# A change to a kernel

A Trainium2 kernel in Tile. Each change is traced through the code before it is run; then its result is given, and at the end why.

## The inputs

From the reference program:

~~~python
kernel_name = 'mk_adj_preln_d1_adj_768_5037e4'
def setup_inputs(seed: int = 0):
    np.random.seed(seed)
    _w = jnp.asarray
    def _rec_inputs():
        import jax
        import jax.numpy as jnp
        _gk = jax.random.key(seed)
        x = -0.001003 + 1 * jax.random.normal(jax.random.fold_in(_gk, 1), (64, 256, 768), jnp.float32)
        _a = jax.random.bernoulli(jax.random.fold_in(_gk, 2), 0.015625, (64, 256, 256))
        adj = _a.astype(jnp.int32)
        return x, adj
    x, adj = _rec_inputs()
    def _L0_gnn_setup():
        import jax, jax.numpy as jnp
        import numpy as np
        B, L, H = (8, 256, 768)
        R = 128
        NUM_REL = 80
        NUM_BASE = NUM_REL // 2
        key = jax.random.key(seed)
        ks = jax.random.split(key, 12)
        s = 0.02
        E = jax.random.normal(ks[3], (NUM_REL, R), jnp.float32) * s
        E = E.at[0].set(0.0)
        return {'hidden_states': jax.random.normal(ks[0], (B, L, H), jnp.float32), 'heads': jax.random.randint(ks[1], (B, L, L), 0, 2), 'rels': jax.random.randint(ks[2], (B, L, L), 0, NUM_BASE), 'E': E, 'Wadj': jax.random.normal(ks[4], (H, H), jnp.float32) * s, 'badj': jnp.zeros((H,), jnp.float32), 'Wrev': jax.random.normal(ks[5], (H, H), jnp.float32) * s, 'brev': jnp.zeros((H,), jnp.float32), 'Wself': jax.random.normal(ks[6], (H, H), jnp.float32) * s, 'bself': jnp.zeros((H,), jnp.float32), 'Wr': jax.random.normal(ks[7], (H, R), jnp.float32) * s, 'br': jnp.zeros((H,), jnp.float32), 'Wrr': jax.random.normal(ks[8], (H, R), jnp.float32) * s, 'brr': jnp.zeros((H,), jnp.float32)}
    _L0_gnn_all = _L0_gnn_setup()
    _L0_gnn_in = {k: v for k, v in _L0_gnn_all.items() if k in ('E', 'Wadj', 'badj', 'Wrev', 'brev', 'Wself', 'bself', 'Wr', 'br', 'Wrr', 'brr', )}
    del _L0_gnn_all
    return {
        "x": x,
        "adj": adj,
        "L0_gnn_E": _L0_gnn_in["E"],
        "L0_gnn_Wadj": _L0_gnn_in["Wadj"],
        "L0_gnn_badj": _L0_gnn_in["badj"],
        "L0_gnn_Wrev": _L0_gnn_in["Wrev"],
        "L0_gnn_brev": _L0_gnn_in["brev"],
        "L0_gnn_Wself": _L0_gnn_in["Wself"],
        "L0_gnn_bself": _L0_gnn_in["bself"],
        "L0_gnn_Wr": _L0_gnn_in["Wr"],
        "L0_gnn_br": _L0_gnn_in["br"],
        "L0_gnn_Wrr": _L0_gnn_in["Wrr"],
        "L0_gnn_brr": _L0_gnn_in["brr"],
    }
~~~

## The kernel

This version passes the check below. Parts that the changes do not touch are left out, as marked.

~~~python
from contextlib import ExitStack
import concourse.bass as bass
import concourse.tile as tile
from concourse import mybir
from concourse.bass import ts
from concourse.masks import make_identity
from concourse._compat import with_exitstack
F32 = mybir.dt.float32
F32R = mybir.dt.float32r
BF16 = mybir.dt.bfloat16
I32 = mybir.dt.int32
AF = mybir.ActivationFunctionType
ALU = mybir.AluOpType
AX = mybir.AxisListType
# ... lines 15 to 22 stand in the diff
    9: ("a0+a2", "+20"),
    15: ("b1+b2", "+11"),
    10: ("b2-a1", "+22 -11"),
    11: ("a1", "-12 +22 +10"),
    2: ("a2+b2", "+21 -01 -22"),
    3: ("a1+b1", "+12 -02 -11"),
    8: ("a1+b0+b1", "+02 -10"),
    6: ("a0+a2+b2", "+01 -20"),
    4: ("b2", "+21 -11 -20"),
    14: ("a0+a1+b0+b1", "-02"),
    12: ("a0+a2+b0+b2", "-01"),
    13: ("a0", "-00 +20 +02"),
    1: ("b0", "-00 +10 +01"),
}
LEFT1 = {
    "b0+b1": ("b0", ALU.add, "b1", "t0"),
    "b2-a1": ("b2", ALU.subtract, "a1", "t1"),
    "a1+b1": ("a1", ALU.add, "b1", "t2"),
    "a1+b0+b1": ("a1+b1", ALU.add, "b0", "b0"),
    "a0+a1+b0+b1": ("a0", ALU.add, "a1+b0+b1", "b1"),
    "a2+b2": ("a2", ALU.add, "b2", "a2"),
}
LEFT2 = {
    "a0+a2": ("a0", ALU.add, "a2", "a0"),
    "a1+a2": ("a1", ALU.add, "a2", "a1"),
    "a0+a2+b2": ("a0+a2", ALU.add, "b2", "a2"),
    "b1+b2": ("b1", ALU.add, "b2", "b1"),
    "a0+a2+b0+b2": ("b0", ALU.add, "a0+a2+b2", "a0+a2"),
# ... lines 51 to 64 stand in the diff
    (9, "x", None, ((1, 0, 0),)),
    (15, "u", None, None),
    (7, "v", None, ((1, 0, 1, 2),)),
    (6, "x", None, ((1, 0, 1),)),
    (15, "u", None, ((1, 1, 1, 2),)),
    (4, "t", None, None),
    (12, "x", 4, ((-1, 1, 1),)),
    (4, "t", None, ((-1, 0, 1), (1, 1, 1))),
# ... lines 73 to 80 stand in the diff
    tc: tile.TileContext,
    x: bass.AP,
    x_t: bass.AP,
    adj: bass.AP,
    e_t: bass.AP,
    wadj_t: bass.AP,
    wrev_t: bass.AP,
    wself_t: bass.AP,
    wr_t: bass.AP,
    wrr_t: bass.AP,
    bias: bass.AP,
    out: bass.AP,
):
    nc = tc.nc
    B, L, H = x.shape
    NREL = e_t.shape[1]
    NBASE = NREL // 2
    C = L // P
    F = H // P
    HO = H // 2
    NB = H // 3
    NROW = 5
    x_v = x.rearrange("b (c p) d -> b p c d", p=P)
    xt_v = x_t.rearrange("b (f p) i -> b p f i", p=P)
    adj_v = adj.rearrange("b (c p) s j -> b p c s j", p=P)
    out_v = out.rearrange("b (c p) d -> b p c d", p=P)
    const = ctx.enter_context(tc.tile_pool(name="const", bufs=1))
    ident = const.tile([P, P], F32, name="ident")
    make_identity(nc, ident)
    ones = const.tile([P, 1], F32, name="ones")
    nc.vector.memset(ones, 1.0)
    half = const.tile([P, C], F32, name="half")
    nc.vector.memset(half, -0.5)
# ... lines 114 to 160 stand in the diff
            work = pool2.tile([P, sum(sizes.values())], F32, tag="X", name="rows_work")
            wr = pool2.tile([P, 2, H], F32, tag="Xs", name="rows_wr")
            at = 0
            for n, size in sizes.items():
                R[n] = work[:, at : at + size]
                at += size
            for k in range(2):
                R[f"wr{k}"] = wr[:, k, :]
            nc.gpsimd.memset(work[:, : at - NREL], 0.0)
            R["full"] = R["full"].rearrange("p (k n) -> p k n", n=NB)
# ... lines 171 to 175 left out
            for q in range(4):
                nc.sync.dma_start(brow[q * 32 : q * 32 + NROW, :], bias)
        def prepare_rows():
            eT, brow, pick = (R[n] for n in ("eT", "brow", "pick"))
            wr = R["wr0"], R["wr1"]
            for k, at in ((0, 1), (1, NBASE + 1)):
                to = pick[:, k, :].rearrange("p (q r) -> p q r", q=4)[:, :, 3 + k]
                nc.scalar.activation(to, eT[:, at : at + 1].to_broadcast([P, 4]), AF.Copy)
            for n in range(2):
                pr = ps2.tile([P, 512], F32, tag="pa", name=f"pr{n}")
                for k in range(2):
                    nc.tensor.matmul(pr[:, :HO], pick[:, k, :], wr[k][:, ts(n, HO)], start=(k == 0), stop=(k == 1))
# ... lines 188 to 194 stand in the diff
                    if of == c and minus is None:
                        nc.scalar.activation(full[at, k, :], brow[at, ts(plus, NB)], AF.Copy)
                    elif of == c and plus is None:
                        nc.scalar.activation(full[at, k, :], brow[at, ts(minus, NB)], AF.Copy, scale=-1.0)
                    elif of == c:
                        nc.gpsimd.tensor_tensor(
                            full[at, k, :], brow[at, ts(plus, NB)], brow[at, ts(minus, NB)], op=ALU.subtract
                        )
            nc.scalar.activation(hi, full, AF.Copy)
            nc.gpsimd.tensor_tensor(rows, full, hi.bitcast(F32), op=ALU.subtract)
            for q in (0, 2):
                at = slice(q * 32, (q + 1) * 32)
                nc.scalar.activation(rows[at], hi[at].bitcast(F32), AF.Copy)
# ... lines 208 to 254 stand in the diff
            nc.vector.tensor_scalar(t[:, :, 0:2], t[:, :, 3:5], 0.0, None, op0=ALU.is_gt)
            nc.vector.tensor_scalar(v[:, :, RDEG : RRDEG + 1], t[:, :, 3:5], 1.0, None, op0=ALU.max)
            nc.vector.reciprocal(v[:, :, RDEG : RRDEG + 1], v[:, :, RDEG : RRDEG + 1])
            to = v.rearrange("p c (k r) -> p c k r", k=2)[:, :, :, :NROW]
            nc.vector.tensor_copy(to, t.unsqueeze(2).to_broadcast([P, C, 2, NROW]))
        def spread(b):
            s = S[b]
            v = cols[b % 2]
            pt = ps1.tile([P, P], F32, tag="pt", name=f"pt_{b}")
# ... lines 264 to 297 stand in the diff
            s = S[b]
# ... lines 299 to 313 stand in the diff
            k = 0
            for c in range(C):
                for part in range(2):
                    nc.tensor.matmul(
                        pa, hilo[:, part, c, ts(f, P)], s["a"][:, c, :, :].rearrange("p s i -> p (s i)"),
                        start=(k == 0), stop=(k == 2 * C - 1),
                    )
                    k += 1
            nc.vector.tensor_mul(
                s["X"][:, f, :, :].rearrange("p s i -> p (s i)"), pa, s["row"][:, 2:4, :].rearrange("p s i -> p (s i)")
            )
        def combine_left(b, name, eng=None):
            L = S[b]["L"]
            x, op, y, home = {**LEFT1, **LEFT2}[name]
            if home in L:
                L[name] = L[home]
# ... lines 330 to 407 stand in the diff
            pf = ps1.tile([P, P], F32, tag="pt", name="pf")
# ... lines 409 to 555 stand in the diff
            nc.vector.memset(cols[i], 0.0)
# ... lines 557 to 565 stand in the diff
        pool1 = sub.enter_context(tc.tile_pool(name="g1", bufs=1))
        psum = sub.enter_context(tc.tile_pool(name="gp", bufs=2, space=bass.MemoryType.PSUM))
        w_sb = [pool1.tile([P, F, H], F32, name=f"g_w{i}") for i in range(3)]
        for t, src in zip(w_sb, (wadj_t, wrev_t, wself_t)):
            nc.sync.dma_start(t, src.rearrange("(f p) o -> p f o", p=P))
        brow = pool1.tile([NROW, H], F32, name="g_brow")
        nc.sync.dma_start(brow, bias)
        eT = pool1.tile([P, NREL], F32, name="g_eT")
        nc.sync.dma_start(eT, e_t)
        wide = pool1.tile([P, P], F32, name="g_ones")
        nc.vector.memset(wide, 1.0)
        ew = pool1.tile([NREL, 2, H], F32, name="g_ew")
        for s, src in enumerate((wr_t, wrr_t)):
            w = pool1.tile([P, H], F32, name=f"g_wr{s}")
            nc.sync.dma_start(w, src)
            for n in range(2):
                pe = psum.tile([P, 512], F32, tag="po", name=f"g_pe{s}{n}")
                nc.tensor.matmul(pe[:NREL, :HO], eT, w[:, ts(n, HO)], start=True, stop=True)
                nc.vector.tensor_copy(ew[:, s, ts(n, HO)], pe[:NREL, :HO])
        with tc.For_i(0, B, 1) as b:
            x_sb = pool1.tile([P, C, H], F32, name="g_x")
            nc.sync.dma_start(x_sb, x_v[b])
            adj_sb = pool1.tile([P, C, 2, L], I32, name="g_adj")
            nc.sync.dma_start(adj_sb, adj_v[b])
            val = pool1.tile([P, C, 2, L], F32, name="g_val")
            nc.vector.tensor_copy(val, adj_sb)
            stats = pool1.tile([P, C, 2, 6], F32, name="g_stats")
            mv = pool1.tile([P, C, 2], F32, name="g_mv")
            h = pool1.tile([P, C, H], F32, name="g_h")
            for c in range(C):
                for n in range(2):
                    nc.vector.bn_stats(stats[:, c, n, :], x_sb[:, c, ts(n, HO)])
                nc.vector.bn_aggr(mv[:, c, :], stats[:, c, :, :])
            nc.vector.tensor_scalar(mv[:, :, 1], mv[:, :, 1], EPS, None, op0=ALU.add)
            nc.gpsimd.tensor_tensor(mv[:, :, 1], mv[:, :, 1], half, op=ALU.pow)
            for c in range(C):
                nc.vector.tensor_scalar(
                    h[:, c, :], x_sb[:, c, :], mv[:, c, 0:1], 0.0, op0=ALU.subtract, op1=ALU.max
                )
                nc.vector.tensor_scalar(h[:, c, :], h[:, c, :], mv[:, c, 1:2], None, op0=ALU.mult)
            tok = pool1.tile([P, C, NROW], F32, name="g_tok")
            nc.vector.memset(tok, 1.0)
            for k in range(2):
                nc.vector.tensor_reduce(tok[:, :, 4 - k], val[:, :, k, :], AX.X, ALU.add)
            nc.vector.tensor_scalar(tok[:, :, 0:2], tok[:, :, 3:5], 0.0, None, op0=ALU.is_gt)
            nc.vector.scalar_tensor_tensor(
                tok[:, :, 0:2], tok[:, :, 3:5], 0.0, tok[:, :, 0:2], op0=ALU.min, op1=ALU.add
            )
            tokT = pool1.tile([NROW, L], F32, name="g_tokT")
            for c in range(C):
                pt = psum.tile([P, 512], F32, tag="pt", name=f"g_pt{c}")
                nc.tensor.transpose(pt[:NROW, :P], tok[:, c, :], ident)
                nc.vector.tensor_copy(tokT[:, ts(c, P)], pt[:NROW, :P])
# ... lines 619 to 623 left out
            rdeg = pool1.tile([P, 2 * L], F32, name="g_rdeg")
            nc.vector.tensor_scalar(rdeg, pd, 0.0, None, op0=ALU.is_le)
            nc.vector.scalar_tensor_tensor(rdeg, pd, 0.0, rdeg, op0=ALU.max, op1=ALU.add)
            nc.vector.reciprocal(rdeg, rdeg)
            left = pool1.tile([P, F, 3, L], F32, name="g_left")
            for f in range(F):
                pa = psum.tile([P, 512], F32, tag="pt", name=f"g_pa{f}")
                for c in range(C):
                    nc.tensor.matmul(
                        pa, h[:, c, ts(f, P)], val[:, c].rearrange("p s i -> p (s i)"),
# ... lines 634 to 637 left out
                for c in range(C):
                    nc.tensor.transpose(ph[:, ts(c, P)], h[:, c, ts(f, P)], ident)
                nc.vector.tensor_copy(left[:, f, 2, :], ph[:, :L])
            junk = pool1.tile([P, L], F32, name="g_junk")
            idx = pool1.tile([P, C, 2, L], F32, name="g_idx")
            for c in range(C):
                fwd, ifwd = val[:, c, 1, :], idx[:, c, 1, :]
                rev, irev = val[:, c, 0, :], idx[:, c, 0, :]
                nc.vector.tensor_scalar(ifwd, fwd, 0.0, float(NREL), op0=ALU.is_lt, op1=ALU.mult)
                nc.vector.tensor_add(ifwd, ifwd, fwd)
                nc.vector.tensor_scalar(ifwd, ifwd, 0.0, float(NREL - 1), op0=ALU.max, op1=ALU.min)
                nc.vector.tensor_scalar(irev, rev, float(NBASE), float(NREL - 1), op0=ALU.add, op1=ALU.min)
                nc.vector.scalar_tensor_tensor(irev, rev, 0.0, irev, op0=ALU.is_gt, op1=ALU.mult)
            sums = pool1.tile([P, NREL], F32, name="g_sums")
            sumsT = pool1.tile([NREL, 2, L], F32, name="g_sumsT")
            for s in range(2):
                for c in range(C):
                    for k in range(NREL):
                        nc.vector.scalar_tensor_tensor(
                            junk, idx[:, c, 1 - s, :], float(k), val[:, c, 1 - s, :], op0=ALU.is_equal, op1=ALU.mult,
                            accum_out=sums[:, k : k + 1],
                        )
                    ps = psum.tile([P, 512], F32, tag="pt", name=f"g_ps{s}{c}")
                    nc.tensor.transpose(ps[:NREL, :P], sums, ident)
                    nc.vector.tensor_copy(sumsT[:, s, ts(c, P)], ps[:NREL, :P])
            for c in range(C):
                for n in range(2):
                    terms = [(tokT[:, ts(c, P)], brow)]
                    terms += [(sumsT[:, s, ts(c, P)], ew[:, s, :]) for s in range(2)]
                    terms += [(left[:, f, s, ts(c, P)], w_sb[s][:, f, :]) for f in range(F) for s in range(3)]
                    po = psum.tile([P, 512], F32, tag="po", name=f"g_po{c}{n}")
                    for k, (lhsT, w) in enumerate(terms):
                        nc.tensor.matmul(
                            po[:, :HO], lhsT, w[:, ts(n, HO)], start=(k == 0), stop=(k == len(terms) - 1)
                        )
                    o = x_sb[:, c, ts(n, HO)]
                    nc.vector.tensor_add(o, po[:, :HO], o)
            nc.sync.dma_start(out_v[b], x_sb)
    with ExitStack() as main:
        with tc.manual_schedule():
            main_path(main)
    any_other = nc.values_load(flag[0:1, 0:1])
    with tc.If(any_other > 0), ExitStack() as sub:
# ... lines 681 to 684 left out
def kernel(**inputs):
# ... lines 686 to 690 left out
    x, adj = _np.asarray(inputs["x"]), _np.asarray(inputs["adj"])
    given = {
        "x": x,
        "x_t": x.transpose(0, 2, 1),
        "adj": _np.stack([adj.transpose(0, 2, 1), adj], axis=2),
        **{n: _np.asarray(inputs[_PRE + n]).T for n in _TRANSPOSED},
        "bias": _np.stack([_np.asarray(inputs[_PRE + n]) for n in _ROWS]),
# ... lines 698 to 700 left out
    for name, a in given.items():
        a = _np.ascontiguousarray(a)
        arrays[f"in_{name}_dram"] = a
        args.append(nc.dram_tensor(f"in_{name}_dram", a.shape, _mybir.dt.from_np(a.dtype), kind="ExternalInput").ap())
    args.append(nc.dram_tensor("out_0_dram", x.shape, _mybir.dt.float32, kind="ExternalOutput").ap())
# ... lines 706 to 709 left out
~~~

## The check

Each version is built for the chip and then run in the instruction-level simulator with its race detector on. The run must end, and the outputs must be finite and agree with the reference within bounds. A version can fail by a data race, a semaphore race, a deadlock, NaN or inf, wrong values, a read of memory that it has not written, or a refusal by the build. The simulator fills memory that was never written with NaN and refuses most reads of bytes that still belong to an earlier tile. Tile gives a tile its slot at its first write; tiles of one tag take their slots in the order in which the code first writes them, while other ready work may be reordered; a deadlock over slots is found when the kernel is built. The race detector takes semaphore waits and drains, with what follows from them, as order. Queue order serves between TensorE's matmuls and transposes, except in the row-tile case below; on another engine it does not order a compute instruction's write after an earlier compute instruction's read, whatever the distance. It also counts as data races, when nothing orders them, two engines on one PSUM bank and 32-partition quadrant, reads included; two matmuls from different row tiles of one tiling mode into one bank and quadrant; and two Pool instructions in which different Q7 cores both read or both write the same 16 partitions, the cores being counted from each operand's start partition. A wait on an engine's compute instruction covers its earlier compute instructions. Most reads of SBUF or PSUM bytes last written under another tensor's name are refused, padding included.

## Change 1, to the kernel above

~~~diff
--- before.py
+++ after.py
@@ -15,8 +15,8 @@
 P = 128
 EPS = 1e-5
 NMEAN, RSTD, RDEG, RRDEG = 8, 9, 10, 11
-FIRST = -4096
 STEP = 4096.0
+LOWER = 1.0 - 2.0**-13
 PRODUCTS = {
     5: ("b0+b1", "+10"),
     7: ("a1+a2", "+22"),
@@ -51,14 +51,23 @@
 }
 ROWS = ((0, 1, None), (1, 2, None), (0, None, 2), (0, 2, 0), (1, None, 1), (1, 1, 0))
 ORDER1 = (
+    (10, "z", None, None),
+    0,
+    (5, "y", None, None),
+    1,
+    (10, "z", None, ((1, 1, 2),)),
     (5, "y", None, ((1, 1, 0),)),
-    (10, "z", None, ((1, 1, 2),)),
+    2,
+    3,
     (8, "y", None, ((1, 1, 2),)),
+    4,
+    (11, "w", None, None),
+    5,
+    (14, "y", 2, ((-1, 0, 2),)),
     (11, "w", None, ((-1, 0, 2),)),
-    (14, "y", 2, ((-1, 0, 2),)),
+    (2, "z", 0, ((1, 0, 1),)),
     (3, "w", 1, ((1, 1, 2),)),
     (13, "y", 3, ((-1, 0, 0),)),
-    (2, "z", 0, ((1, 0, 1),)),
 )
 ORDER2 = (
     (7, "v", None, None),
@@ -73,8 +82,15 @@
     (9, "x", None, None),
     (1, "x", 5, ((-1, 1, 0),)),
 )
-WORDS = {9: (5, 10), 7: (8, 11), 15: (14, 3), 4: (13, 2)}
-LEFT_WORDS = (("x", "t0"), ("a", "a", "t1"), ("adj", "row", "t2"))
+PLACES1 = {
+    5: (0, 12, 13), 10: (1, 8, 9), 8: (2,), 11: (3, 10, 11), 14: (4,), 3: (5,), 13: (6,), 2: (7,),
+    "22": (8,), "11": (9,), "20": (10,), "01": (11,),
+}
+PLACES2 = {
+    7: (8, 3, 4), 9: (9, 10, 11), 15: (1, 7, 5), 6: (12,), 4: (13, 6, 14), 12: (0,), 1: (2,),
+    "10": (3,),
+}
+IN_WORDS = {5: 2, 10: 3, 11: 4, 9: 1, 7: 1, 15: 2, 4: 2}
 @with_exitstack
 def kernel_body(
     ctx: ExitStack,
@@ -114,47 +130,81 @@
     others = const.tile([P, B], F32, name="others")
     flag = const.tile([1, 1], I32, name="flag")
     def main_path(main: ExitStack):
+        first_sweep, first_banks = ExitStack(), ExitStack()
         pool1 = main.enter_context(tc.tile_pool(name="pool1", bufs=1))
         pool2 = main.enter_context(tc.tile_pool(name="pool2", bufs=2))
         pool3 = main.enter_context(tc.tile_pool(name="pool3", bufs=3))
         dram = main.enter_context(tc.tile_pool(name="dram", bufs=3, space=bass.MemoryType.DRAM))
         kept = main.enter_context(tc.tile_pool(name="kept", bufs=1, space=bass.MemoryType.DRAM))
-        ps3 = main.enter_context(tc.tile_pool(name="ps3", bufs=3, space=bass.MemoryType.PSUM))
-        ps2 = main.enter_context(tc.tile_pool(name="ps2", bufs=2, space=bass.MemoryType.PSUM))
-        ps1 = main.enter_context(tc.tile_pool(name="ps1", bufs=1, space=bass.MemoryType.PSUM))
-        W = {n: pool1.tile([P, F, NB], F32, name=f"w{n}") for n in PRODUCTS}
+        ps = main.enter_context(tc.tile_pool(name="ps", bufs=1, space=bass.MemoryType.PSUM))
+        first1 = first_sweep.enter_context(tc.tile_pool(name="first1", bufs=1))
+        first2 = first_sweep.enter_context(tc.tile_pool(name="first2", bufs=2))
+        ps1 = first_banks.enter_context(tc.tile_pool(name="ps1", bufs=1, space=bass.MemoryType.PSUM))
+        ps2 = first_banks.enter_context(tc.tile_pool(name="ps2", bufs=2, space=bass.MemoryType.PSUM))
+        second = {}
         rows = pool1.tile([P, len(ROWS), NB], F32R, name="rows")
-        hilo = pool1.tile([P, 2, C, H], F32R, tag="hilo", name="hilo")
-        xT = pool1.tile([P, F, L], F32, tag="xT", name="xT")
+        hilo = first1.tile([P, 2, C, H], F32R, name="hilo")
+        xT = first1.tile([P, F, L], F32, name="xT")
         tok = [pool1.tile([P, C, NROW], F32, name=f"tok{i}") for i in range(2)]
         cols = [pool1.tile([P, C, 64], F32, name=f"cols{i}") for i in range(2)]
-        def load_weights(products):
-            for n in products:
-                right = PRODUCTS[n][1]
+        W, words = {}, {}
+        def place(i, dtype, name):
+            pool = second["pool"] if i == 14 else pool1
+            return pool.tile([P, F, NB], dtype, tag=f"w{i}", name=name)
+        def load_weights(places, which):
+            for n in which:
+                right = PRODUCTS[n][1] if n in PRODUCTS else "+" + n
                 k, o = int(right[1]), int(right[2])
+                W[n] = place(places[n][0], F32, f"w{n}")
                 v = (wadj_t, wrev_t, wself_t)[k].rearrange("(f p) o -> p f o", p=P)
                 nc.sync.dma_start(W[n], v[:, :, ts(o, NB)])
-        single = {right[1:]: n for n, (_, right) in PRODUCTS.items() if len(right) == 3}
-        turned = set()
+                if len(right) == 3:
+                    W[right[1:]] = W[n]
         def turn(n):
-            if PRODUCTS[n][1][0] == "-" and n not in turned:
-                nc.scalar.activation(W[n], W[n], AF.Copy, scale=-1.0)
-                turned.add(n)
+            nc.scalar.activation(W[n], W[n], AF.Copy, scale=-1.0)
+            W["-" + PRODUCTS[n][1][1:]] = W.pop(PRODUCTS[n][1][1:])
         def combine_weights(n, eng):
             first, *others = PRODUCTS[n][1].split()
-            if not others:
-                turn(n)
-            for k, other in enumerate(others):
-                m = single[other[1:]]
-                turn(m)
-                if other[0] == PRODUCTS[m][1][0]:
-                    if first[0] == "-" and k == 0:
-                        eng.tensor_tensor(W[n], W[m], W[n], op=ALU.subtract)
-                    else:
-                        eng.tensor_tensor(W[n], W[n], W[m], op=ALU.add)
+            sign = first[0]
+            for other in others:
+                m = W.get(other[1:])
+                same = other[0] == "+"
+                if m is None:
+                    m, same = W["-" + other[1:]], not same
+                if same and sign == "-":
+                    eng.tensor_tensor(W[n], m, W[n], op=ALU.subtract)
                 else:
-                    assert first[0] == "+" or k > 0
-                    eng.tensor_tensor(W[n], W[n], W[m], op=ALU.subtract)
+                    assert sign == "+"
+                    eng.tensor_tensor(W[n], W[n], m, op=ALU.add if same else ALU.subtract)
+                sign = "+"
+        def split_right(places, n):
+            first, diff = (place(i, F32R, f"w{n}_{i}") for i in places[n][1:])
+            nc.scalar.activation(first, W[n], AF.Copy, scale=LOWER)
+            nc.vector.tensor_tensor(diff, W[n], first.bitcast(F32), op=ALU.subtract)
+            others = place(places[n][0], F32R, f"w{n}_others")
+            nc.scalar.activation(others, diff.bitcast(F32), AF.Copy, scale=STEP)
+            nc.vector.scalar_tensor_tensor(
+                diff, first.bitcast(F32), -1.0 / STEP, diff.bitcast(F32), op0=ALU.mult, op1=ALU.add
+            )
+            words[n] = first, others, diff
+        def top_copy(b, name, of):
+            top = ps.tile([P, H], F32, tag="top", name=f"top_{name}_{b}")
+            nc.scalar.activation(top.rearrange("p (f i) -> p f i", i=of.shape[-1]), of, AF.Copy)
+            return top
+        made = [0]
+        def split_left(b, n):
+            value = S[b]["L"][PRODUCTS[n][0]]
+            sets = 3 if second else 2
+            tags = [("l00", "l01", "l02"), ("l10", "l11", "l12"), ("t0", "t1", "t2")][made[0] % sets]
+            made[0] += 1
+            first, others, diff = (
+                pool1.tile([P, F, P], F32R, tag=tag, name=f"{tag}_{n}_{b}") for tag in tags
+            )
+            nc.scalar.activation(first, value, AF.Copy, scale=LOWER)
+            top = top_copy(b, n, first.bitcast(F32)).rearrange("p (f i) -> p f i", f=F)
+            nc.vector.tensor_tensor(others, value, top, op=ALU.subtract)
+            nc.vector.scalar_tensor_tensor(diff, others.bitcast(F32), -STEP, top, op0=ALU.mult, op1=ALU.add)
+            words[b, n] = first, others, diff
         R = {}
         def load_rows():
             sizes = {"full": len(ROWS) * NB, "brow": H, "pick": 2 * P, "eT": NREL}
@@ -188,7 +238,7 @@
                 nc.vector.tensor_add(brow[:, ts(n, HO)], brow[:, ts(n, HO)], pr[:, :HO])
         def place_rows():
             brow, full = R["brow"], R["full"]
-            hi = W[1].bitcast(F32R)
+            hi = place(12, F32R, "rows_hi")
             for c in range(C):
                 at = slice(c * 64, (c + 1) * 64)
                 for k, (of, plus, minus) in enumerate(ROWS):
@@ -208,47 +258,48 @@
         S = [{} for _ in range(B)]
         def load_x(b):
             s = S[b]
-            s["x"] = pool1.tile([P, C, H], F32, tag="x", name=f"x_{b}")
+            s["x"] = first1.tile([P, C, H], F32, tag="x", name=f"x_{b}")
             nc.sync.dma_start(s["x"], x_v[b])
         def load_adj(b):
             s = S[b]
-            s["adj"] = pool1.tile([P, C, 2, L], I32, tag="adj", name=f"adj_{b}")
+            s["adj"] = first1.tile([P, C, 2, L], I32, tag="adj", name=f"adj_{b}")
             nc.sync.dma_start(s["adj"], adj_v[b])
         def load_xt(b):
-            s = S[b]
             nc.sync.dma_start(xT, xt_v[b])
-        def load_sums(b, sweep):
-            s = S[b]
-            s["o"] = pool2.tile([P, C, H], F32, tag="o", name=f"o{sweep}_{b}")
-            nc.sync.dma_start(s["o"], x_v[b] if sweep == 1 else s["sums"])
+        def load_sums(b, c, sweep):
+            s = S[b]
+            s["o", c] = pool3.tile([P, H], F32, tag="o", name=f"o{sweep}_{c}_{b}")
+            nc.sync.dma_start(s["o", c], x_v[b][:, c, :] if sweep == 1 else s["sums"][:, c, :])
         def store_sums(b, c, sweep):
             s = S[b]
             if sweep == 1 and "sums" not in s:
                 s["sums"] = kept.tile([P, C, H], F32, name=f"sums_{b}")
             to = s["sums"] if sweep == 1 else out_v[b]
-            nc.sync.dma_start(to[:, c, :], s["o"][:, c, :])
+            nc.sync.dma_start(to[:, c, :], s["o", c])
         def degrees(b):
             s = S[b]
             t = tok[b % 2]
-            s["a"] = pool2.tile([P, C, 2, L], F32R, tag="a", name=f"a_{b}")
-            s["squares"] = pool2.tile([P, C], F32, tag="squares", name=f"squares_{b}")
+            s["a"] = first2.tile([P, C, 2, L], F32R, tag="a", name=f"a_{b}")
+            s["squares"] = first2.tile([P, C], F32, tag="squares", name=f"squares_{b}")
             for c in range(C):
                 for k in range(2):
-                    nc.scalar.activation(s["a"][:, c, k, :], s["adj"][:, c, k, :], AF.Copy, accum_out=t[:, c, 4 - k : 5 - k])
-                junk = pool1.tile([P, L], BF16, tag="junk", name=f"junk_{b}_{c}")
+                    nc.scalar.activation(
+                        s["a"][:, c, k, :], s["adj"][:, c, k, :], AF.Copy, accum_out=t[:, c, 4 - k : 5 - k]
+                    )
+                junk = first1.tile([P, L], BF16, tag="junk", name=f"junk_{b}_{c}")
                 nc.scalar.activation(junk, s["adj"][:, c, 1, :], AF.Square, accum_out=s["squares"][:, c : c + 1])
         def statistics(b):
             s = S[b]
             t, v = tok[b % 2], cols[b % 2]
-            stats = pool2.tile([P, C, 2, 6], F32, tag="stats", name=f"stats_{b}")
+            stats = first2.tile([P, C, 2, 6], F32, tag="stats", name=f"stats_{b}")
             for c in range(C):
                 for n in range(2):
-                    nc.vector.bn_stats(stats[:, c, n, :], s["x"][:, c, ts(n, HO)])
+                    nc.vector.bn_stats(stats[:, c, n, :], (s["o", c] if b == 0 else s["x"][:, c, :])[:, ts(n, HO)])
                 nc.vector.bn_aggr(v[:, c, NMEAN : RSTD + 1], stats[:, c, :, :])
             nc.vector.tensor_scalar(v[:, :, RSTD], v[:, :, RSTD], EPS, None, op0=ALU.add)
             nc.gpsimd.tensor_tensor(v[:, :, RSTD], v[:, :, RSTD], half, op=ALU.pow)
             nc.vector.tensor_scalar(v[:, :, NMEAN], v[:, :, NMEAN], -1.0, None, op0=ALU.mult)
-            rest = pool2.tile([P, C], F32, tag="rest", name=f"rest_{b}")
+            rest = first2.tile([P, C], F32, tag="rest", name=f"rest_{b}")
             nc.vector.scalar_tensor_tensor(
                 rest, s["squares"], 1.0, t[:, :, 3], op0=ALU.mult, op1=ALU.subtract, accum_out=others[:, b : b + 1]
             )
@@ -264,34 +315,37 @@
             nc.tensor.transpose(pt, v.rearrange("p c k -> p (c k)"), ident)
             line = pool2.tile([P, P], F32, tag="line", name=f"line_{b}")
             nc.scalar.activation(line, pt, AF.Copy)
-            s["tokT"] = pool3.tile([P, P], F32R, tag="tokT", name=f"tokT_{b}")
-            nc.scalar.activation(s["tokT"], line, AF.Copy)
             d = dram.tile([4, C, P], F32, tag="d", name=f"d_{b}")
             for c in range(C):
                 nc.sync.dma_start(d[:, c, :], line[c * 64 + NMEAN : c * 64 + RRDEG + 1, :])
-            s["row"] = pool1.tile([P, 4, L], F32, tag="row", name=f"row_{b}")
+            s["row"] = first1.tile([P, 4, L], F32, tag="row", name=f"row_{b}")
             nc.sync.dma_start(
                 s["row"].rearrange("p k i -> p (k i)"), d.rearrange("k c p -> (k c p)").partition_broadcast(P)
             )
+            s["tokT"] = pool3.tile([P, P], F32R, tag="tokT", name=f"tokT_{b}")
+            nc.scalar.activation(s["tokT"], line, AF.Copy)
             s["line"] = kept.tile([P, P], F32, name=f"kept_line_{b}")
             nc.sync.dma_start(s["line"], line)
-        def normalise(b, c, last):
+        def normalise(b):
             s = S[b]
             v = cols[b % 2]
-            rstd = v[:, c, RSTD : RSTD + 1]
-            hx, hi, lo = (v[:, c, :] for v in (s["x"], hilo[:, 0], hilo[:, 1]))
-            if last:
-                nc.vector.scalar_tensor_tensor(lo, hx, rstd, hi.bitcast(F32), op0=ALU.mult, op1=ALU.subtract)
-            else:
-                nc.scalar.activation(hx, hx, AF.Relu, bias=v[:, c, NMEAN : NMEAN + 1])
-                nc.scalar.activation(hi, hx, AF.Copy, scale=rstd)
+            if b == 0:
+                s["x"] = place(13, F32, "x_0").rearrange("p f n -> p (f n)").rearrange("p (c h) -> p c h", c=C)
+            for c in range(C):
+                hx = s["x"][:, c, :]
+                nc.scalar.activation(hx, s["o", c] if b == 0 else hx, AF.Relu, bias=v[:, c, NMEAN : NMEAN + 1])
+                nc.scalar.activation(hilo[:, 0, c, :], hx, AF.Copy, scale=v[:, c, RSTD : RSTD + 1])
+        def second_half(b, c):
+            rstd = cols[b % 2][:, c, RSTD : RSTD + 1]
+            top = top_copy(b, f"h{c}", hilo[:, 0, c, :].bitcast(F32).unsqueeze(1))
+            nc.vector.scalar_tensor_tensor(
+                hilo[:, 1, c, :], S[b]["x"][:, c, :], rstd, top, op0=ALU.mult, op1=ALU.subtract
+            )
         def new_left(b, sweep):
             s = S[b]
-            third = sweep == 2 and b % 3 == 0 and b > 0
-            s["X"] = (pool1 if third else pool2).tile(
-                [P, F, 2, L], F32, tag="hilo" if third else "X", name=f"X{sweep}_{b}"
-            )
-            s["Xs"] = (pool1 if third else pool2).tile([P, F, L], F32, tag="xT" if third else "Xs", name=f"Xs{sweep}_{b}")
+            pools = (second["pool"], second["pool"]) if sweep == 2 and b % 3 == 1 else (pool2, pool2)
+            s["X"] = pools[0].tile([P, F, 2, L], F32, tag="X", name=f"X{sweep}_{b}")
+            s["Xs"] = pools[1].tile([P, F, L], F32, tag="Xs", name=f"Xs{sweep}_{b}")
             s["L"] = {f"{'ab'[c]}{k}": s["X"][:, :, k, ts(c, P)] for c in range(C) for k in range(2)}
             s["L"] |= {f"{'ab'[c]}2": s["Xs"][:, :, ts(c, P)] for c in range(C)}
         def store_left(b):
@@ -299,15 +353,21 @@
             for n, many in (("X", 2), ("Xs", 1)):
                 s["kept_" + n] = kept.tile([P, F, many, L], F32, name=f"kept_{n}_{b}")
                 nc.scalar.dma_start(s["kept_" + n], s[n] if many > 1 else s[n].unsqueeze(2))
-        def self_features(b):
-            s = S[b]
-            row = s["row"]
-            parts = ((nc.gpsimd, 0, F),) if b > 0 else ((nc.gpsimd, 0, F // 2), (nc.vector, F // 2, F))
-            for eng, f0, f1 in parts:
+        def load_left(b):
+            s = S[b]
+            new_left(b, 2)
+            nc.scalar.dma_start(s["X"], s["kept_X"])
+            nc.scalar.dma_start(s["Xs"], s["kept_Xs"][:, :, 0, :])
+            s["line2"] = pool2.tile([P, P], F32, tag="line", name=f"line2_{b}")
+            nc.sync.dma_start(s["line2"], s["line"])
+        def self_features(b, parts=((0, F),)):
+            row = S[b]["row"]
+            for (f0, f1), eng in zip(parts, (nc.gpsimd, nc.vector)):
                 for k, op in ((0, ALU.add), (1, ALU.mult)):
                     v = xT[:, f0:f1, :]
                     eng.tensor_tensor(v, v, row[:, k : k + 1, :].to_broadcast([P, f1 - f0, L]), op=op)
-            nc.scalar.activation(s["Xs"], xT, AF.Relu)
+        def relu_features(b):
+            nc.scalar.activation(S[b]["Xs"], xT, AF.Relu)
         def aggregate(b, f):
             s = S[b]
             pa = ps2.tile([P, 512], F32, tag="pa", name=f"pa_{b}_{f}")
@@ -330,78 +390,54 @@
             else:
                 L[name] = pool1.tile([P, F, P], F32, tag=home, name=f"{name}_{b}")
             (eng or nc.gpsimd).tensor_tensor(L[name], L[x], L[y], op=op)
-        left_words, right_words = {}, {}
-        def split_left(b, n):
-            value = S[b]["L"][PRODUCTS[n][0]]
-            words = []
-            for tag in LEFT_WORDS[len(left_words) % 3]:
-                many = 2 if tag == "x" else 1
-                pool = pool2 if tag == "a" else pool1
-                t = pool.tile([P, many, F, P], F32R, tag=tag, name=f"words{len(words)}_{n}_{b}")
-                words += [t[:, k] for k in range(many)]
-            top = pool2.tile([P, F, P], F32, tag="top", name=f"top{n}_{b}")
-            nc.vector.tensor_scalar(top.bitcast(I32), value.bitcast(I32), FIRST, None, op0=ALU.bitwise_and)
-            nc.scalar.activation(words[0], top, AF.Copy)
-            nc.vector.tensor_tensor(words[1], value, top, op=ALU.subtract)
-            nc.vector.scalar_tensor_tensor(words[2], words[1].bitcast(F32), -STEP, top, op0=ALU.mult, op1=ALU.add)
-            left_words[b, n] = words
-        def split_right(n):
-            work = pool1.tile([P, 2, F, NB], F32, tag="hilo", name=f"work{n}")
-            top, rest = work[:, 0], work[:, 1]
-            nc.vector.tensor_scalar(top.bitcast(I32), W[n].bitcast(I32), FIRST, None, op0=ALU.bitwise_and)
-            nc.gpsimd.tensor_tensor(rest, W[n], top, op=ALU.subtract)
-            first, others, diff = (
-                pool1.tile([P, F, NB], F32R, tag=f"w{m}", name=f"w{n}_{k}")
-                for k, m in enumerate((WORDS[n][0], n, WORDS[n][1]))
-            )
-            nc.scalar.activation(first, top, AF.Copy)
-            nc.scalar.activation(others, rest, AF.Copy, scale=STEP)
-            nc.vector.scalar_tensor_tensor(diff, top, -1.0 / STEP, rest, op0=ALU.mult, op1=ALU.add)
-            right_words[n] = first, others, diff
-        def product_first(b, n, ps):
-            l, r = left_words[b, n], right_words[n]
+        def product_first(b, n, bank):
+            l, r = words[b, n], words[n]
             for k in range(2):
                 for f in range(F):
                     nc.tensor.matmul(
-                        ps, l[k][:, f, :], r[k][:, f, :], start=(k == 0 and f == 0), stop=(k == 1 and f == F - 1)
+                        bank, l[k][:, f, :], r[k][:, f, :], start=(k == 0 and f == 0), stop=(k == 1 and f == F - 1)
                     )
-            nc.scalar.activation(ps, ps, AF.Copy, scale=1.0 + 1.0 / STEP)
-        def product(b, n, ps, start, row=None):
-            words = (b, n) in left_words
-            if words:
-                l, r, start = left_words[b, n][2], right_words[n][2], False
+            nc.scalar.activation(bank, bank, AF.Copy, scale=1.0 + 1.0 / STEP)
+        def product(b, n, bank, start, row=None):
+            if (b, n) in words:
+                l, r, start = words[b, n][2], words[n][2], False
             else:
                 l, r = S[b]["L"][PRODUCTS[n][0]], W[n]
             for f in range(F):
                 nc.tensor.matmul(
-                    ps, l[:, f, :], r[:, f, :], start=(start and f == 0), stop=(row is None and f == F - 1),
+                    bank, l[:, f, :], r[:, f, :], start=(start and f == 0), stop=(row is None and f == F - 1),
                     skip_group_check=not start,
                 )
             if row is not None:
-                nc.tensor.matmul(ps, S[b]["tokT"], rows[:, row, :], start=False, stop=True, skip_group_check=not start)
-        def add_out(b, ps, sign, c, n, many=1):
-            o = S[b]["o"][:, c, n * NB : (n + many) * NB]
+                nc.tensor.matmul(bank, S[b]["tokT"], rows[:, row, :], start=False, stop=True, skip_group_check=not start)
+        def add_out(b, bank, sign, c, n, many=1):
+            o = S[b]["o", c][:, n * NB : (n + many) * NB]
             if many > 1:
                 o = o.rearrange("p (k n) -> p k n", k=many)
-                ps = ps.unsqueeze(1).to_broadcast([P, many, NB])
+                bank = bank.unsqueeze(1).to_broadcast([P, many, NB])
             if sign > 0:
-                nc.vector.tensor_add(o, o, ps)
+                nc.vector.tensor_add(o, o, bank)
             else:
-                nc.vector.tensor_sub(o, o, ps)
-        def multiply(b, n, bank, row, reads, sweep):
+                nc.vector.tensor_sub(o, o, bank)
+        def multiply(b, n, name, row, reads, sweep):
             banks = S[b].setdefault(f"banks{sweep}", {})
-            if reads is None and (b, n) not in left_words:
+            if reads is None and (b, n) not in words:
                 return
-            start = bank not in banks
+            start = name not in banks
             if start:
-                pool, tag = (ps1, "xy"[b % 2] if bank == "x" else bank) if bank in ("x", "y") else (ps3, "q")
-                banks[bank] = pool.tile([P, 512], F32, tag=tag, name=f"{bank}{sweep}_{b}")[:, :NB]
+                if name == "y" or name == "x" and b % 2:
+                    pool, tag = ps, "y"
+                elif name == "x":
+                    pool, tag = second["banks1"], "x"
+                else:
+                    pool, tag = ps2 if sweep == 1 else second["banks3"], "q"
+                banks[name] = pool.tile([P, 512], F32, tag=tag, name=f"{name}{sweep}_{b}")[:, :NB]
             if reads is None:
-                product_first(b, n, banks[bank])
+                product_first(b, n, banks[name])
                 return
-            product(b, n, banks[bank], start, row)
+            product(b, n, banks[name], start, row)
             for read in reads:
-                add_out(b, banks[bank], *read)
+                add_out(b, banks[name], *read)
         def flag_others():
             total = pool1.tile([P, 1], F32, name="total")
             nc.vector.tensor_reduce(total, others, AX.X, ALU.add)
@@ -409,147 +445,182 @@
             nc.tensor.matmul(pf[:1, :1], total, ones[:, :1], start=True, stop=True)
             nc.vector.tensor_scalar(flag, pf[:1, :1], 1.0, None, op0=ALU.min)
         def start():
-            load_x(0)
+            load_sums(0, 0, 1)
+            load_sums(0, 1, 1)
             load_adj(0)
             load_xt(0)
-            load_weights((5,))
+            load_weights(PLACES1, (10,))
             degrees(0)
             statistics(0)
             spread(0)
+            load_adj(1)
+            load_x(1)
+            load_weights(PLACES1, ("11", 5))
             load_rows()
-            load_weights((10, 15, 8))
-            load_adj(1)
-            load_sums(0, 1)
-            for c in range(C):
-                normalise(0, c, False)
-                normalise(0, c, True)
-            load_x(1)
-            load_weights((7, 11, 14, 3, 13, 9, 2, 12))
+            load_weights(PLACES1, (8, 11, "22"))
+            normalise(0)
+            for c in range(C):
+                second_half(0, c)
+            degrees(1)
+            load_adj(2)
             new_left(0, 1)
-            self_features(0)
+            self_features(0, ((0, F // 2), (F // 2, F)))
+            relu_features(0)
             for f in range(F):
                 aggregate(0, f)
+            load_weights(PLACES1, (14, 2, "01", 3, 13, "20"))
+            statistics(1)
             prepare_rows()
             load_xt(1)
             store_left(0)
-            degrees(1)
-            load_adj(2)
-            combine_left(0, "b0+b1")
-            combine_left(0, "b2-a1", nc.vector)
+            combine_left(0, "b2-a1")
+            combine_left(0, "b0+b1", nc.vector)
             combine_left(0, "a1+b1")
             combine_left(0, "a1+b0+b1")
             combine_weights(10, nc.vector)
         def first_step(k):
-            if k == 0:
+            if k == 4:
+                combine_weights(8, nc.vector)
                 turn(14)
-            if k < len(ORDER1) - 2 and ORDER1[k + 2][0] != 14:
-                combine_weights(ORDER1[k + 2][0], nc.vector)
-            if k == 1:
-                statistics(1)
-            if k == 2:
+                normalise(1)
+            if k == 5:
+                combine_weights(11, nc.vector)
+                spread(1)
                 place_rows()
-                spread(1)
-            if k == 3:
-                for c in range(C):
-                    normalise(1, c, False)
-                    normalise(1, c, True)
+            if k == 8:
+                combine_weights(2, nc.vector)
+            if k == 10:
+                second_half(1, 0)
+                second_half(1, 1)
                 load_x(2)
+                combine_weights(3, nc.vector)
+            if k == 12:
+                combine_weights(13, nc.vector)
         def others_of_step(M, A, N, k):
             if A is not None:
                 if k == 0:
                     new_left(A, 1)
                     self_features(A)
-                for f in ((0, 1), (2, 3), (4,), (5,))[k] if 0 <= k < 4 else ():
-                    aggregate(A, f)
-                if k == 3:
+                if k == 7:
+                    relu_features(A)
+                if k == 12:
                     store_left(A)
             if N is not None:
                 if k == 0:
                     degrees(N)
-                if k == 1:
+                if k == 3:
                     statistics(N)
+                if k == 6 and N + 1 < B:
+                    load_adj(N + 1)
+                if k == 8:
                     load_xt(N)
-                if k == 2 and N + 1 < B:
-                    load_adj(N + 1)
-                if k == 3:
                     spread(N)
-                if k == 4:
-                    for c in range(C):
-                        normalise(N, c, False)
-                if k in (5, 6):
-                    normalise(N, k - 5, True)
-                if k == 6 and N + 1 < B:
+                if k == 11:
+                    normalise(N)
+                if k in (12, 13):
+                    second_half(N, k - 12)
+                if k == 13 and N + 1 < B:
                     load_x(N + 1)
         def step1(t):
             M, A, N = t, t + 1, t + 2
             A, N = (b if b < B else None for b in (A, N))
-            wait = {0: 4, 1: 2}.get(t, 0)
+            wait = {0: 9, 1: 4}.get(t, 0)
             if A is not None:
-                load_sums(A, 1)
-            for k, product_of in enumerate(ORDER1):
+                load_sums(A, 1, 1)
+            for k, part in enumerate(ORDER1):
                 if t == 0:
                     first_step(k)
-                if k == 2:
+                if k == 5 and M >= IN_WORDS[11]:
+                    split_left(M, 11)
+                if k == 7:
                     combine_left(M, "a0+a1+b0+b1")
-                if k == 3:
+                if k == 9:
                     combine_left(M, "a2+b2")
-                multiply(M, *product_of, 1)
+                if not isinstance(part, int):
+                    multiply(M, *part, 1)
+                    n, reads = part[0], part[-1]
+                    if reads and n in IN_WORDS and M == IN_WORDS[n] - 1:
+                        split_right(PLACES1, n)
                 for at in range(k, k + 1 if k + 1 < len(ORDER1) else k + 1 + wait):
-                    others_of_step(M, A, N, at - wait)
-                if t == B - 1 and k == 2:
-                    flag_others()
-                    load_sums(0, 2)
-                    front2(0)
-                if k == 5:
+                    at -= wait
+                    if A is not None and at >= 0 and isinstance(ORDER1[at], int):
+                        aggregate(A, ORDER1[at])
+                    others_of_step(M, A, N, at)
+                if A is None:
+                    last_step(k)
+                if k == 13 and A is not None:
+                    for name in ("b2-a1", "b0+b1"):
+                        combine_left(A, name)
+                if k == 15:
                     store_sums(M, 1, 1)
-            if t == 1:
-                for n in (12, 6, 4, 1):
-                    combine_weights(n, nc.vector)
+                    if A is not None:
+                        load_sums(A, 0, 1)
             if A is not None:
-                for name in ("b0+b1", "b2-a1", "a1+b1", "a1+b0+b1"):
+                for name in ("a1+b1", "a1+b0+b1"):
                     combine_left(A, name)
+                for n in (10, 5):
+                    if A >= IN_WORDS[n]:
+                        split_left(A, n)
             store_sums(M, 0, 1)
-        def front2(b):
-            s = S[b]
-            new_left(b, 2)
-            nc.scalar.dma_start(s["X"], s["kept_X"])
-            nc.scalar.dma_start(s["Xs"], s["kept_Xs"][:, :, 0, :])
-            line = pool2.tile([P, P], F32, tag="line", name=f"line2_{b}")
-            nc.sync.dma_start(line, s["line"])
-            s["line2"] = line
+        def last_step(k):
+            if k == 0:
+                first_sweep.close()
+                second["pool"] = main.enter_context(tc.tile_pool(name="second", bufs=1))
+                load_left(0)
+                load_sums(0, 0, 2)
+                load_left(1)
+            if k == 4:
+                load_weights(PLACES2, (7, 9, 15))
+            if k == 5:
+                load_weights(PLACES2, (6, 4, 12))
+                flag_others()
+                for name in LEFT2:
+                    if name != "a0+a2+b0+b2":
+                        combine_left(0, name)
+            if k == 8:
+                load_weights(PLACES2, (1,))
+            if k == 13:
+                load_weights(PLACES2, ("10",))
+                combine_weights(6, nc.vector)
+            if k == 14:
+                combine_weights(4, nc.vector)
+            if k == 15:
+                turn(12)
+            if k == 16:
+                combine_weights(1, nc.vector)
         def step2(t):
             M, A = t, t + 1
             s = S[M]
+            if M == 0:
+                load_sums(0, 1, 2)
             if A < B:
-                load_sums(A, 2)
-            if M > 0 and M + 2 < B:
-                front2(M + 2)
-            if M == 0:
-                front2(1)
+                load_sums(A, 0, 2)
+            if M + 2 < B:
+                load_left(M + 2)
             s["tokT"] = pool3.tile([P, P], F32R, tag="tokT", name=f"tokT2_{M}")
             nc.scalar.activation(s["tokT"], s["line2"], AF.Copy)
             for k, (n, *how) in enumerate(ORDER2):
                 b = A if (n, how[-1]) == (9, None) else M
-                if k == (2 if M == 0 else 0):
+                if k == (2 if M < IN_WORDS[9] else 0):
                     combine_left(M, "a0+a2+b0+b2")
                 if k == 0 and A < B:
-                    ahead2(A)
+                    for name in LEFT2:
+                        if name != "a0+a2+b0+b2":
+                            combine_left(A, name)
                 if b < B:
                     multiply(b, n, *how, 2)
-                if M == 0 and n in WORDS and how[-1] is not None:
-                    split_right(n)
-                if k == 1 and M > 0:
+                if how[-1] and n in IN_WORDS and M == IN_WORDS[n] - 1:
+                    split_right(PLACES2, n)
+                if k == 1 and M >= IN_WORDS[4]:
                     split_left(M, 4)
-                if A < B and k in (3, 5, 8):
-                    split_left(A, {3: 9, 5: 7, 8: 15}[k])
+                for at, m in ((4, 9), (5, 7), (8, 15)):
+                    if k == at and IN_WORDS[m] <= A < B:
+                        split_left(A, m)
                 if how[-1] and n == 4:
                     store_sums(M, 0, 2)
+                    if A < B:
+                        load_sums(A, 1, 2)
             store_sums(M, 1, 2)
-            if M == 0 and B > 2:
-                front2(2)
-        def ahead2(b):
-            for name in ("a0+a2", "a1+a2", "a0+a2+b2", "b1+b2"):
-                combine_left(b, name)
         nc.scalar.activation(half[:, :1], half[:, :1], AF.Copy)
         for i in range(2):
             nc.vector.memset(tok[i], 1.0)
@@ -557,9 +628,9 @@
         start()
         for t in range(B):
             step1(t)
-            if t == 0:
-                load_weights((6, 4, 1))
-        ahead2(0)
+        first_banks.close()
+        second["banks1"] = main.enter_context(tc.tile_pool(name="second1", bufs=1, space=bass.MemoryType.PSUM))
+        second["banks3"] = main.enter_context(tc.tile_pool(name="second3", bufs=4, space=bass.MemoryType.PSUM))
         for t in range(B):
             step2(t)
     def general_path(sub: ExitStack):
~~~

### Trace

1. The hunks in order.
 - Constants: `FIRST` goes, `LOWER` comes. `ORDER1` grows to 17 entries, with integers standing for aggregates. `PLACES1`, `PLACES2` and `IN_WORDS` replace the old word tables.
 - Pools: `first1`, `first2`, `ps`, `ps1` and `ps2` replace the old split. Weights go to tags w0 to w14 through `place`. The new split code uses tags `l00`..`l12`, `t0`..`t2` and the PSUM tag `top`.
 - `place_rows`: `hi` moves to tag w12.
 - Loads and statistics: `o` becomes one `[P, H]` tile per c with three buffers; `spread`, `normalise`, `second_half`, `new_left` and `load_left` are rewritten.
 - Products: banks are picked by name and sweep.
 - `start`, `first_step`, `others_of_step`, `step1`, `last_step` and `step2` are rewritten. `first_sweep.close()` runs inside the last step of sweep 1.

2. PSUM banks. `top` is 768 fp32 = 3072 bytes, so two banks; `y` takes one, so `ps` holds 3. `ps1` has `pt` (1), and `ps2` has `pa` (2) and `q` (2). The sum is 8. After `first_banks.close()`, `second1` has `x` (1) and `second3` has `q` (4), with 3 in `ps`: 8 again. This fits exactly in both sweeps.

3. SBUF in bytes per partition, which is close to the limit.
 - pool1: rows 6144, w0 to w13 14·6144 = 86016, `t0`..`t2` 9216, the six `l` tags 18432, tok 128, cols 1024, total 32. That is 120992.
 - pool2: X 24576, Xs 12288, line 1024. That is 37888.
 - pool3: o 9216, tokT 1536. That is 10752.
 - first1: hilo 12288, xT 6144, x 6144, adj 4096, row 4096, junk 512. That is 33280.
 - first2: a 8192 and 320 of small tiles. That is 8512.
 - const: 512 + 32 + 32 + 256 + 32 = 864.
 The sum is 212288, against about 208 KiB usable, the figure the Trainium skill's page "SBUF — State Buffer" gives. About 500 bytes remain. In sweep 2, `second` needs 12288 + 6144 + 6144 = 24576, less than the 41792 given back. Space holds for the printed tiles.

4. Weight signs. Product 10: `W[10]` holds 22 and subtracts `W["11"]`. Product 8 (k=4): 02 − 10, with `turn(14)` only afterwards. Product 11 (k=5): 22 − 12, then + 10. Product 2 (k=8): 21 − 01 − 22. Product 3 (k=10): "02" is gone, so `W["-02"]` with `same` flipped is added, giving 12 − 02 − 11. Product 13 (k=12): 20 − 00, then minus (−02). Each is combined before its first use at k = 4, 8, 13, 14, 15, 16. The values agree with `PRODUCTS`.

5. Does `hilo` get overwritten early? At t=0, `normalise(1)` at k=4 follows the six `aggregate(0, f)` calls of `start`; `second_half(1, ...)` is at k=10, ahead of `aggregate(1, 0)` at the same k. From t=1 on, `aggregate(A, 5)` at position 11 stands before `normalise(N)` at 11. Closed by the order of those two calls in the `at` loop.

6. `spread(N)` stands at position 8, but `aggregate(A, 4)` and `aggregate(A, 5)`, at 9 and 11, still read `row` of A, and `row` has one buffer. The DMA of row_N waits on the sync queue for the multiplies of A. Those need `hilo`, `a` and a `pa` bank, none fed by a later sync DMA. The wait ends, so this costs only time.

7. The `o` slots. At t=0 three are held: (0,0), (0,1), (1,1). At k=15 `store_sums(M, 1, 1)` comes first and `load_sums(A, 0, 1)` takes the slot it frees. c=1 has its last read at k=15 (product 3) and c=0 at k=16 (product 13). With slots from a free pool this closes. In sweep 2 the c=0 store follows the last c=0 read, product 4.

8. Left word tags: `sets = 3 if second else 2` and `[made[0] % sets]`. `made` by hand:
 - end of t=1: A=2, product 5 → 0.
 - end of t=2: A=3, product 10 → 1, product 5 → 2.
 - end of t=3: A=4, product 10 → 3, product 5 → 4.
 - t=4, k=5: product 11 → 5.
 Thereafter there are three per batch, so product 11 of batch M gets 5 + 3(M−4).
 With two sets, batch 4 puts 10 in set 1, 5 in set 0 and 11 in set 1; the reads of 10 end at k=4, before k=5. Batch 5: 10 in set 0, 5 in set 1, 11 in set 0, the same pattern. The middle of the sweep is sound.

9. The last trip, t=63. `A` is None, so at k=0 `last_step(0)` runs `second["pool"] = ...`, and `second` is no longer empty. At k=5, `split_left(63, 11)` therefore picks from three sets. `made` is 5 + 3·59 = 182, and 182 % 3 = 2, so the tags are `("t0", "t1", "t2")` in pool1, one buffer each. Are those slots free at that point? At the end of t=62, `combine_left(63, "a1+b1")` made a tile with home `t2`, since `t2` is no key of L. Product 3 has left operand "a1+b1" and is not in `IN_WORDS`, so `product` reads that tile straight from `S[b]["L"]`, at k=15. The `t0` and `t1` tiles were copied into words for 5 and 10, and their readers are done. The `t2` tile has a live reader ahead.

10. Follow `t2`. `diff` of product 11 takes it at its first write, the `scalar_tensor_tensor` on VectorE at k=5, so that write waits for product 3. Product 11 at k=13 reads `words[63, 11][2]`, which is `diff`, so it waits for the write. Product 3 at k=15 adds into the same bank, `w`, with `start` False, after the matmuls and the `add_out` of product 11. So diff → product 3 → product 11 → diff. Could reordering free it? No: the shared accumulation bank ties product 3 behind product 11 whatever the queues do. VectorE also stands blocked in front of the `add_out` calls.

11. Remaining places. Tag w12 (`rows_hi`) is finished in `place_rows` at t=0, and `split_right(5)` takes it at t=1. `x_0` in w13 is last read by `second_half(0, 1)`. In sweep 2 the even and odd `x` banks are distinct, so product 9 for A can start before product 1 of M. `first_sweep.close()` comes after the last use of `xT`, `row` and `a`, which ended in t=62.

12. Weighing. Steps 2 to 7 and 11 close. The tight SBUF sum leaves a small doubt, since some lines are left out. The cycle of steps 9 and 10 does not depend on a schedule: at the last batch the split of product 11 asks for the one `t2` slot while "a1+b1" is held for a matmul behind it. The forecast is a slot deadlock, found when the kernel is built.

Verdict before the run: it deadlocks (chance of passing: 4 in 100).

### Result

The version deadlocked.

~~~text
DeadlockException: Deadlock detected!
Tile t2_11_63_15381 (needed by I-15386, InstTensorScalarPtr from kernel.py::206) is waiting for a slot of tag 't2' of pool 'pool1' (bufs=1); all of that tag's slots are held by a1+b1_63_15299.
Tile w1_15417 (needed by I-15418, InstDMACopy from kernel.py::160) is waiting for a slot of tag 'w2' of pool 'pool1' (bufs=1); all of that tag's slots are held by w8_177.
If the tiles on a line above must be live at the same time, raise bufs= for their tag or give some of them another tag.
  line 777, in kernel: with _tile.TileContext(nc) as tc:
~~~

## Trying a fix

Steps 9 and 10 found this: t2_11_63_15381 is the third-set `diff`, blocked by a1+b1_63_15299. The second line follows: product 8, last reader of w8_177, waits behind product 5's blocked `add_out`, so w1_15417 cannot take tag w2. Sweep 1 needs two sets throughout.

~~~diff
--- before.py
+++ after.py
@@ -195,5 +195,5 @@
         def split_left(b, n):
             value = S[b]["L"][PRODUCTS[n][0]]
-            sets = 3 if second else 2
+            sets = 3 if "banks1" in second else 2
             tags = [("l00", "l01", "l02"), ("l10", "l11", "l12"), ("t0", "t1", "t2")][made[0] % sets]
             made[0] += 1
~~~

`banks1` enters `second` only after `step1(63)`. Product 11 of batch 63 now gets 182 % 2 = 0, the set product 10 left at k=4. Sweep 2 starts at 183 with three sets; each reuse there follows the old words' last product. No space is added. The risk is a fault hidden behind the first, such as line2_2 needing line2_0's slot before the `tokT` copy, though that copy is on another queue. Chance of passing: 82 in 100.

The patched version read memory that it had not written, or went out of bounds.

~~~text
RuntimeError: Attempt to read data for sbuf tensor Xs1_1_362 (id: 65) accessed memory that's potentially conflicting with
  - rows_wr_168 (line 212, id: 36)
~~~

### A second try, on top of the first

The deadlock is gone: this run passed the slot check and shows a fault it hid. Xs1_1_362 is batch 1's `Xs`, read while its bytes last belonged to rows_wr_168, the earlier holder in tag `Xs`. At t=0 `wait` is 9, so `relu_features(A)` of position 7 runs at k=16. The change's `if k == 13 and A is not None` ignores `wait`: "b2-a1" reads `b2` at k=13, before that write. At that k only `aggregate(1, 0)` and `aggregate(1, 1)`, at k=10 and 12, stand before it. At t=1, with `wait` 4, it also precedes `aggregate(2, 5)` at k=15. Both combines need the delayed position. Moving them into `others_of_step` at 13 puts them after position 11 in every trip, and before "a1+b0+b1" overwrites `b0`.

~~~diff
--- before.py
+++ after.py
@@ -506,4 +506,7 @@
                 if k == 12:
                     store_left(A)
+                if k == 13:
+                    for name in ("b2-a1", "b0+b1"):
+                        combine_left(A, name)
             if N is not None:
                 if k == 0:
@@ -549,7 +552,4 @@
                 if A is None:
                     last_step(k)
-                if k == 13 and A is not None:
-                    for name in ("b2-a1", "b0+b1"):
-                        combine_left(A, name)
                 if k == 15:
                     store_sums(M, 1, 1)
~~~

At t=0 and t=1 position 13 falls in the extended range at k=16, after the ReLU and all six aggregates; from t=2 on it stays at k=13. Tags `t0` and `t1` were last read by k=5, so their slots are free, and no space is added. The remaining risk is a race or wrong value later in the run, since the simulator stopped early, in batch 1's preparation. Chance of passing: 80 in 100.

The patched version passed the check.

The patched version passed, though it was not run on a chip. The run confirms that two sets in sweep 1 and both combines at position 13 suffice together; neither hunk was shown sufficient alone. The patch cures both faults. It keeps three sets for sweep 2 and gives up the third only in the last trip of sweep 1, and the combines' early start at `t` = 0 and 1. By the code, the end of `step1`, beside "a1+b1", would also stand after their producers, but that was not run.

## Why change 1 failed

Two rules decide. A tile takes its slot at its first write, in code order within its tag, and a slot is freed only after its tile's last access, read or write: a rule of Tile. The kernel before the change chose its left words with `len(left_words) % 3` in sweep 2 only, so no words competed with the sums of sweep 1 for `t2`.

The second rule is Tile's too: a read depends only on writes that stand before it in the code, so one placed ahead of its producer gets no wait for it. The check fills unwritten memory with NaN and refuses most reads of bytes last written under another tensor's name. Before the change, the combines stood after the loop of `step1`, past every delayed aggregate and the ReLU. The change moved two of them to an undelayed `k` = 13, while `wait` still shifted their producers. The last patch shifts them with their producers.

On a chip. The build stops while the instructions are being ordered, so no program exists and nothing reaches a chip.

The trace in hindsight. Steps 8 to 10 decided the first result, and they hold: 182 % 3 = 2.

The trace omitted a second fault, which the first run with a patch showed. At `t` = 0, `k` = 13 is position 4 of the delayed work, and at `t` = 1 it is position 9, so the two combines moved by the change came ahead of some of their producers. Step 5 followed the same `at` loop for `hilo`, but no step followed it for the left operands. At `t` = 63 `A` is None, so this fault plays no part in the deadlock.

The patched version leaves pools and tile sizes unchanged and passed, so the tiles of step 3 fit; the margin still assumes that the left-out lines allocate nothing more.

To carry over. When a change picks tile tags by whether a shared dict is non-empty, find the first line that fills the dict, and check on that trip whether the old tile of any tag in the enlarged set has a reader still ahead that itself waits, through its data, a bank or a queue, for the new tile. A reader ahead that does not depend on the new tile only makes the new write wait. When a step is delayed by an offset such as `wait`, check that calls keyed to the undelayed index still follow the writes they read.
